# Routing-weight arithmetic moved from VectorE to GpSimd, with the VectorE prologue and the scale-batch schedule retimed

A Trainium2 kernel in raw Bass, reviewed for correctness before it was run.

## The reference

~~~python
import numpy as np
import jax
import jax.numpy as jnp
def _softmax(x, axis=-1):
    return jax.nn.softmax(x, axis=axis)
def _gelu(x):
    return jax.nn.gelu(x, approximate=True)
def _silu(x):
    return jax.nn.silu(x)
def _sigmoid(x):
    return jax.nn.sigmoid(x)
def _layernorm(x, axis=-1, eps=1e-05):
    m = jnp.mean(x, axis=axis, keepdims=True)
    v = jnp.var(x, axis=axis, keepdims=True)
    return (x - m) / jnp.sqrt(v + eps)
def _scatter_add(tgt, idx, src, axis=0):
    return tgt.at[idx].add(src)
def _segment_sum(src, seg, n):
    return jax.ops.segment_sum(src, seg, n)
kernel_name = 'mk_cond_resid_d1_seqx_r8_198ce9'
def setup_inputs(seed: int=0):
    np.random.seed(seed)
    _w = jnp.asarray
    def _rec_inputs():
        import jax
        import jax.numpy as jnp
        _rk = jax.random.key(seed)
        x = 7.22e-05 + 1 * jax.random.normal(jax.random.fold_in(_rk, 1), (32, 128, 128), jnp.float32)
        _lenS = 128 - jax.random.randint(jax.random.fold_in(_rk, 7), (32,), 0, max(1, 128 // 4) + 1, jnp.int32)
        _lenS2 = 128 - jax.random.randint(jax.random.fold_in(_rk, 8), (32,), 0, max(1, 128 // 4) + 1, jnp.int32)
        cond_8 = -0.104238 + 1.01173 * jax.random.normal(jax.random.fold_in(_rk, 11), (32, 8), jnp.float32)
        return (x, cond_8)
    x, cond_8 = _rec_inputs()
    def _L0_cond_setup():
        import jax, jax.numpy as jnp
        import numpy as np
        TOP_K = 2
        NUM_MOE_LAYERS = 12
        def _gemma_mlp(x, gate_w, up_w, down_w):
            g = jnp.einsum('bsh,hi->bsi', x, gate_w)
            u = jnp.einsum('bsh,hi->bsi', x, up_w)
            return jnp.einsum('bsi,ih->bsh', jax.nn.gelu(g, approximate=True) * u, down_w)
        key = jax.random.key(seed)
        ks = jax.random.split(key, 8)
        B, S, H, I, E = (32, 32, 128, 512, 8)
        std = 0.02
        return {'x': jax.random.normal(ks[0], (B, S, H), jnp.float32), 'router_logits': jax.random.normal(ks[1], (B, E), jnp.float32), 'skill_gate': jax.random.normal(ks[2], (E, H, I), jnp.float32) * std, 'skill_up': jax.random.normal(ks[3], (E, H, I), jnp.float32) * std, 'skill_down': jax.random.normal(ks[4], (E, I, H), jnp.float32) * std, 'shared_gate': jax.random.normal(ks[5], (H, I), jnp.float32) * std, 'shared_up': jax.random.normal(ks[6], (H, I), jnp.float32) * std, 'shared_down': jax.random.normal(ks[7], (I, H), jnp.float32) * std}
    _L0_cond_all = _L0_cond_setup()
    _L0_cond_in = {k: v for k, v in _L0_cond_all.items() if k in ('skill_gate', 'skill_up', 'skill_down', 'shared_gate', 'shared_up', 'shared_down')}
    del _L0_cond_all
    return {'x': x, 'cond_8': cond_8, 'L0_cond_skill_gate': _L0_cond_in['skill_gate'], 'L0_cond_skill_up': _L0_cond_in['skill_up'], 'L0_cond_skill_down': _L0_cond_in['skill_down'], 'L0_cond_shared_gate': _L0_cond_in['shared_gate'], 'L0_cond_shared_up': _L0_cond_in['shared_up'], 'L0_cond_shared_down': _L0_cond_in['shared_down']}
def reference(x, cond_8, L0_cond_skill_gate, L0_cond_skill_up, L0_cond_skill_down, L0_cond_shared_gate, L0_cond_shared_up, L0_cond_shared_down):
    import jax
    import jax.numpy as jnp
    def _L0_cond_ref(x, router_logits, skill_gate, skill_up, skill_down, shared_gate, shared_up, shared_down):
        import jax, jax.numpy as jnp
        import numpy as np
        TOP_K = 2
        NUM_MOE_LAYERS = 12
        def _gemma_mlp(x, gate_w, up_w, down_w):
            g = jnp.einsum('bsh,hi->bsi', x, gate_w)
            u = jnp.einsum('bsh,hi->bsi', x, up_w)
            return jnp.einsum('bsi,ih->bsh', jax.nn.gelu(g, approximate=True) * u, down_w)
        B = x.shape[0]
        E = skill_gate.shape[0]
        rw = jax.nn.softmax(router_logits.astype(jnp.float32), axis=-1)
        w, sel = jax.lax.top_k(rw, TOP_K)
        w = w / w.sum(axis=-1, keepdims=True)
        w = w.astype(x.dtype)
        scale = 1.0 / NUM_MOE_LAYERS
        w = scale * w + (1.0 - scale) * jax.lax.stop_gradient(w)
        dense_w = jnp.zeros((B, E), x.dtype).at[jnp.arange(B)[:, None], sel].add(w)
        def step(acc, params):
            g, u, d, we = params
            return (acc + we[:, None, None] * _gemma_mlp(x, g, u, d), None)
        out, _ = jax.lax.scan(step, jnp.zeros_like(x), (skill_gate, skill_up, skill_down, dense_w.T))
        out = out + _gemma_mlp(x, shared_gate, shared_up, shared_down)
        return out
    x = x + _L0_cond_ref(x, cond_8, L0_cond_skill_gate, L0_cond_skill_up, L0_cond_skill_down, L0_cond_shared_gate, L0_cond_shared_up, L0_cond_shared_down)
    return x
_drawn_inputs = setup_inputs
def setup_inputs(seed=0):
    import zlib
    import numpy as np
    out = dict(_drawn_inputs(seed))
    spreads = {}
    factors = {'cond_8': 7.115,
     'L0_cond_skill_gate': 6.409,
     'L0_cond_skill_up': 6.323,
     'L0_cond_skill_down': 6.326,
     'L0_cond_shared_gate': 4.734,
     'L0_cond_shared_up': 4.652,
     'L0_cond_shared_down': 4.649}
    for name, (base, spread) in spreads.items():
        noise = np.random.default_rng([zlib.crc32(name.encode()), seed]).standard_normal(out[name].shape)
        drawn = base * np.exp(spread * noise) if base else spread * noise
        out[name] = jnp.asarray(drawn.astype(out[name].dtype))
    for name, factor in factors.items():
        out[name] = (out[name] * factor).astype(out[name].dtype)
    return out
~~~

## The kernel before

This version passed the check below.

~~~python
from contextlib import ExitStack
import concourse.bass as bass
from concourse import mybir
ALU = mybir.AluOpType
ACT = mybir.ActivationFunctionType
AX = mybir.AxisListType
F32 = mybir.dt.float32
F16 = mybir.dt.float16
BF16 = mybir.dt.bfloat16
I32 = mybir.dt.int32
U32 = mybir.dt.uint32
P = 128
TOP_K = 2
NUM_MOE_LAYERS = 12
EXP_MASK = 0x3F800000
SCALE_FIELD = 204
INV_FIELD = 254 - SCALE_FIELD
ONE_EXP = float(2 ** 23)
HIDDEN_SHIFT = float(2.0 ** -43)
NORM_FLOOR = float(2.0 ** -40)
ROW_FLOOR = NORM_FLOOR / P
def build(nc, xT, cond, skills, shared, outT):
    B, E = cond.shape
    H = xT.shape[0]
    S = xT.shape[1] // B
    W = shared.shape[1]
    I = W // 3
    C = I // P
    GR = 512 // S
    G = B // GR
    GN = GR * S
    assert H == P and S == P and I == GN and C == 4 and G == 8 and E == 8
    GATE, UP, DOWN = 0, 1, 2
    SH = G * C
    SK = B * TOP_K
    STEPS = SH + SK
    LAG = 6
    NH = LAG + 1
    N32 = 4
    XF, XA = 2, 5
    NG = 3
    ctx = ExitStack()
    with ctx:
        def sb(name, shape, dt):
            return ctx.enter_context(nc.sbuf_tensor(name, shape, dt))
        def ps(name, shape, dt=F32):
            return ctx.enter_context(nc.psum_tensor(name, shape, dt))
        def sem(name):
            return ctx.enter_context(nc.semaphore(name))
        xT32 = sb("xT32", [P, B * S], F32)
        x2 = sb("x2", [P, B, 2, S], F16)
        wsh32 = sb("wsh32", [P, W], F32)
        wsh = sb("wsh", [P, 3, 2, I], F16)
        wsk32 = sb("wsk32", [P, 3 * E * I], F32)
        wsk = sb("wsk", [P, 3 * 2 * E * I], F16)
        gel = sb("gel", [P, NG, GN], F32)
        h32 = sb("h32", [P, N32, GN], F32)
        h2 = sb("h2", [P, NH, C, 2, S], F16)
        zeros = sb("zeros", [P, GN], BF16)
        ones = sb("ones", [P, P], BF16)
        ident = sb("ident", [P, P], F32)
        parts = sb("parts", [P, E // 2], F32)
        floor = sb("floor", [P, 3 + XF], BF16)
        diag = sb("diag", [P, P], BF16)
        DC, GC, UC, XC, KC = 0, 1, 2, 3, 3 + G
        NS = 6 + G
        n_all = sb("n_all", [P, NS], F32)
        top = sb("top", [P, NS], F32)
        top2 = sb("top2", [P, NS], BF16)
        e_bits = sb("e_bits", [P, NS], U32)
        s_bits = sb("s_bits", [P, NS], I32)
        i_bits = sb("i_bits", [P, NS], I32)
        sc = s_bits[:, :].bitcast(F32)
        inv = i_bits[:, :].bitcast(F32)
        sh_gate = sb("sh_gate", [P, G], F32)
        sh_factor = sb("sh_factor", [P, G], F32)
        sh_inv = sb("sh_inv", [P, G], F32)
        sk_gate = sb("sk_gate", [P, G], F32)
        sk_factor = sb("sk_factor", [P, B, TOP_K], F32)
        sk_inv = sb("sk_inv", [P, G], F32)
        up_inv = sb("up_inv", [P, 1], F32)
        tmp_g = sb("tmp_g", [P, G], F32)
        tmp_k = sb("tmp_k", [P, 2, G], F32)
        logits = sb("logits", [B, E], F32)
        neg_max = sb("neg_max", [B, 1], F32)
        expv = sb("expv", [B, E], F32)
        expsum = sb("expsum", [B, 1], F32)
        rsum = sb("rsum", [B, 1], F32)
        probs = sb("probs", [B, E], F32)
        top_v = sb("top_v", [B, 8], F32)
        top_i = sb("top_i", [B, 8], U32)
        pair = sb("pair", [B, 1], F32)
        rpair = sb("rpair", [B, 1], F32)
        w_raw = sb("w_raw", [B, TOP_K], F32)
        w_live = sb("w_live", [B, TOP_K], F32)
        route = sb("route", [B, 2 * TOP_K], F32)
        warm = sb("warm", [B, 2], F32)
        ones32 = sb("ones32", [B, P], F32)
        spread = sb("spread", [B, B, 2 * TOP_K], F32)
        wexp = sb("wexp", [P, B, TOP_K], F32)
        PER_WORD = 2 * GR
        digit = sb("digit", [1, G, PER_WORD], F32)
        digits = sb("digits", [1, G, PER_WORD], F32)
        words_f = sb("words_f", [1, G], F32)
        words = sb("words", [1, G], I32)
        g_ps = [ps(f"g_ps{k}", [P, GN]) for k in range(2)]
        u_ps = [ps(f"u_ps{k}", [P, GN]) for k in range(2)]
        o_ps = [ps(f"o_ps{k}", [P, GN]) for k in range(2)]
        n_ps = [ps(f"n_ps{k}", [P, GN]) for k in range(2)]
        cond_in = sem("cond_in")
        x_in = [sem(f"x_in{n}") for n in range(4)]
        sh_in = [sem(f"sh_in{q}") for q in range(3)]
        sk_in = [sem(f"sk_in{q}") for q in range(3)]
        zeros_ok = sem("zeros_ok")
        zeroed = sem("zeroed")
        consts = sem("consts")
        r_negmax = sem("r_negmax")
        r_exp = sem("r_exp")
        r_step = sem("r_step")
        r_spread = sem("r_spread")
        r_routed = sem("r_routed")
        r_wexp = sem("r_wexp")
        r_words = sem("r_words")
        top_ok = sem("top_ok")
        part_ok = sem("part_ok")
        gram_ok = sem("gram_ok")
        diag_ok = sem("diag_ok")
        norm_ok = sem("norm_ok")
        n_red = sem("n_red")
        s_step = sem("s_step")
        scaled = sem("scaled")
        t_step = sem("t_step")
        tab_sh = sem("tab_sh")
        tab_sk = sem("tab_sk")
        x_hi_ok = sem("x_hi_ok")
        x_lo_ok = sem("x_lo_ok")
        sh_hi_ok = sem("sh_hi_ok")
        sh_lo_ok = sem("sh_lo_ok")
        sk_hi_ok = sem("sk_hi_ok")
        sk_lo_ok = sem("sk_lo_ok")
        g_ready = sem("g_ready")
        u_ready = sem("u_ready")
        gelu_ok = sem("gelu_ok")
        h_ok = sem("h_ok")
        hi_ok = sem("hi_ok")
        first_down = sem("first_down")
        lo_ok = sem("lo_ok")
        group_done = sem("group_done")
        row_done = sem("row_done")
        group_added = sem("group_added")
        row_added = sem("row_added")
        stored = sem("stored")
        FIRST, X_NEXT, K_GATE, X_REST, K_UP, K_DOWN = range(6)
        K_OF = (K_GATE, K_UP, K_DOWN)
        GRAMS = (K_UP, K_DOWN)
        COLS = [(DC, XC + XF), (XC + XF, XC + XA), (KC, KC + 1), (XC + XA, XC + G), (KC + 1, KC + 2), (KC + 2, KC + 3)]
        def group(t):
            return t // C
        TOP_AT = {1: (2,), 3: (3, 4), 10: (5,), 11: (6,), 12: (7,)}
        TOP_OF = {FIRST: 3 + XF, X_NEXT: 3 + XA, X_REST: 4 + G, K_GATE: 4 + XA}
        PART_AT = {5: (GATE, 0), 6: (GATE, 1), 7: (GATE, 2), 8: (GATE, 3)}
        K_STEPS = {K_UP: 9, K_DOWN: 16}
        MASK_AT = {3: X_NEXT, 8: K_GATE, 12: X_REST, 14: K_UP, 20: K_DOWN}
        SPREAD_AT = {4: X_NEXT, 10: K_GATE, 14: X_REST, 16: K_UP, 22: K_DOWN}
        ROUTE_AT = 6
        ROUTED_AT = 11
        TABLE_AT = {4: X_NEXT, 15: X_REST}
        SKILL_TABLES_AT = 24
        X_AT = {3: 0, 5: 2, 8: 3, 12: 4, 16: 5, 20: 6, 24: 7}
        X_NTH = {1: 1} | {j: n + 2 for n, j in enumerate(X_AT.values())}
        EG = 2
        PIECES = {11 + 2 * n: n for n in range(3 * E // EG)}
        def lag(t):
            return 3 if t < 12 else 4 if t < 18 else 5 if t < 24 else LAG
        def down_of(t):
            return t - lag(t)
        def x_part(j, part):
            return x2[:, j * GR:(j + 1) * GR, part, :]
        def x_full(j):
            return xT32[:, j * GN:(j + 1) * GN].rearrange("p (r s) -> p r s", r=GR)
        def piece_of(n):
            kind, g = divmod(n, E // EG)
            w = EG * I
            a = (kind * E // EG + g) * w
            hi, lo = ((2 * kind + part) * E * I + g * w for part in range(2))
            return kind, wsk32[:, a:a + w], wsk[:, hi:hi + w], wsk[:, lo:lo + w]
        wsk_bytes = wsk[:, :].bitcast(mybir.dt.uint8)
        def high_bits(ap):
            return ap.bitcast(BF16).rearrange("p (n two) -> p n two", two=2)[:, :, 1]
        def hidden_hi(t):
            return h2[:, t % NH, :, 0, :]
        def hidden_lo(t):
            return h2[:, t % NH, :, 1, :]
        def hidden_full(t):
            return h32[:, t % N32, :].rearrange("p (c s) -> p c s", c=C)
        block = ctx.enter_context(nc.Block())
        @block.sync
        def _(sp):
            sp.dma_start(logits[:, :], cond).then_inc(cond_in, 16)
            for q in (GATE, UP, DOWN):
                sp.dma_start(wsh32[:, q * I:(q + 1) * I], shared[:, q * I:(q + 1) * I]).then_inc(sh_in[q], 16)
            for n, (a, b) in enumerate(((1, XF), (XF, XA), (XA, G))):
                sp.dma_start(xT32[:, a * GN:b * GN], xT[:, a * GN:b * GN]).then_inc(x_in[1 + n], 16)
            for q in (GATE, UP, DOWN):
                sp.dma_start(wsk32[:, q * E * I:(q + 1) * E * I], skills[:, q * E * I:(q + 1) * E * I]).then_inc(sk_in[q], 16)
            for j in range(G - 1):
                sp.wait_ge(row_added, GR * (j + 1))
                sp.dma_start(outT[:, j * GN:(j + 1) * GN], xT32[:, j * GN:(j + 1) * GN]).then_inc(stored, 16)
            for a, b in ((B - GR, B - 1), (B - 1, B)):
                sp.wait_ge(row_added, b)
                sp.dma_start(outT[:, a * S:b * S], xT32[:, a * S:b * S]).then_inc(stored, 16)
            sp.wait_ge(stored, 16 * (G + 1))
        @block.gpsimd
        def _(pool):
            nc.gpsimd.memset(zeros[:, :], 0.0).then_inc(zeros_ok, 1)
            nc.gpsimd.memset(ones32[:, :], 1.0).then_inc(consts, 1)
            nc.gpsimd.memset(ones[:, :], 1.0).then_inc(consts, 1)
            nc.gpsimd.memset(floor[:, :], ROW_FLOOR).then_inc(consts, 1)
            nc.gpsimd.memset(ident[:, :], 0.0).then_inc(zeroed, 1)
            pool.wait_ge(zeroed, 1)
            nc.gpsimd.affine_select(out=ident[:, :], in_=ident[:, :], compare_op=ALU.not_equal, fill=1.0, base=0,
                                    pattern=[[-1, P]], channel_multiplier=1).then_inc(consts, 1)
            for m in range(PER_WORD):
                last = nc.gpsimd.memset(digit[:, :, m], float(8 ** m))
            last.then_inc(consts, 1)
            def shared_tables(n):
                a, b = (0 if n == FIRST else COLS[n][0] - XC), COLS[n][1] - XC
                nth = (FIRST, X_NEXT, X_REST).index(n) + 1
                pool.wait_ge(scaled, n + 1)
                if n == FIRST:
                    nc.gpsimd.tensor_scalar(up_inv[:, :], inv[:, UC:UC + 1], 1.0 / HIDDEN_SHIFT, None, ALU.mult).then_inc(t_step, 1)
                nc.gpsimd.tensor_scalar(sh_factor[:, a:b], sc[:, XC + a:XC + b], HIDDEN_SHIFT, sc[:, GC:GC + 1], ALU.mult, ALU.mult)
                nc.gpsimd.tensor_scalar(sh_gate[:, a:b], inv[:, XC + a:XC + b], inv[:, GC:GC + 1], None, ALU.mult)
                pool.wait_ge(t_step, nth)
                nc.gpsimd.tensor_scalar(tmp_g[:, a:b], inv[:, XC + a:XC + b], up_inv[:, 0:1], inv[:, DC:DC + 1],
                                        ALU.mult, ALU.mult).then_inc(t_step, 1)
                pool.wait_ge(t_step, nth + 1)
                nc.gpsimd.tensor_tensor(sh_inv[:, a:b], tmp_g[:, a:b], sh_gate[:, a:b], ALU.mult).then_inc(tab_sh, 1)
            def skill_tables():
                ix, sx = inv[:, XC:XC + G], sc[:, XC:XC + G]
                pool.wait_ge(scaled, K_DOWN + 1)
                nc.gpsimd.tensor_scalar(tmp_k[:, 0, :], sx, HIDDEN_SHIFT, sc[:, KC:KC + 1], ALU.mult, ALU.mult)
                nc.gpsimd.tensor_scalar(tmp_k[:, 1, :], ix, inv[:, KC + 1:KC + 2], 1.0 / HIDDEN_SHIFT, ALU.mult, ALU.mult)
                nc.gpsimd.tensor_scalar(sk_gate[:, :], ix, inv[:, KC:KC + 1], inv[:, KC + 2:KC + 3], ALU.mult, ALU.mult).then_inc(t_step, 1)
                pool.wait_ge(t_step, 5)
                nc.gpsimd.tensor_tensor(sk_inv[:, :], tmp_k[:, 1, :], sk_gate[:, :], ALU.mult).then_inc(t_step, 1)
                pool.wait_ge(t_step, 6)
                nc.gpsimd.tensor_scalar(sk_gate[:, :], ix, inv[:, KC:KC + 1], None, ALU.mult)
                pool.wait_ge(r_wexp, 1)
                nc.gpsimd.tensor_tensor(sk_factor[:, :, :].rearrange("p (j r) k -> p j (r k)", r=GR),
                                        tmp_k[:, 0, :].unsqueeze(2).broadcast_to([P, G, GR * TOP_K]),
                                        wexp[:, :, :].rearrange("p (j r) k -> p j (r k)", r=GR), ALU.mult).then_inc(tab_sk, 1)
            shared_tables(FIRST)
            for t in range(C, STEPS):
                pool.wait_ge(hi_ok, t - C + 1)
                if t in X_AT:
                    pool.wait_ge(x_lo_ok, X_NTH[X_AT[t]])
                if t in PIECES:
                    pool.wait_ge(sk_lo_ok, PIECES[t] + 1)
                nc.gpsimd.tensor_tensor(hidden_lo(t), hidden_full(t), hidden_hi(t), ALU.subtract).then_inc(lo_ok, 1)
                if t in TABLE_AT:
                    shared_tables(TABLE_AT[t])
                if t == SKILL_TABLES_AT:
                    skill_tables()
        @block.scalar
        def _(act):
            act.dma_start(xT32[:, 0:GN], xT[:, 0:GN]).then_inc(x_in[0], 16)
            act.wait_ge(consts, 1)
            nc.scalar.activation(warm[:, 0:1], ones32[:, 0:1], ACT.Exp)
            act.wait_ge(r_negmax, 1)
            act.wait_ge(cond_in, 16)
            nc.scalar.activation(expv[:, :], logits[:, :], ACT.Exp, bias=neg_max[:, 0:1],
                                 accum_out=expsum[:, :]).then_inc(r_exp, 1)
            nc.scalar.activation(warm[:, 1:2], ones32[:, 0:1], ACT.Gelu_apprx_tanh)
            def shared_high(q):
                col = (GC, UC, DC)[q]
                nc.scalar.activation(wsh[:, q, 0, :], wsh32[:, q * I:(q + 1) * I], ACT.Copy,
                                     scale=sc[:, col:col + 1]).then_inc(sh_hi_ok, 1)
            def gelu(t):
                act.wait_ge(g_ready, t + 1)
                if t < C:
                    scale = 1.0
                elif t < SH:
                    scale = sh_gate[:, group(t):group(t) + 1]
                else:
                    scale = sk_gate[:, (t - SH) // 8:(t - SH) // 8 + 1]
                nc.scalar.activation(gel[:, t % NG, :], g_ps[t % 2][:, :], ACT.Gelu_apprx_tanh,
                                     scale=scale).then_inc(gelu_ok, 1)
            def cast(t):
                act.wait_ge(h_ok, t + 1)
                nc.scalar.copy(hidden_hi(t), hidden_full(t)).then_inc(hi_ok, 1)
            def x_high(j):
                act.wait_ge(scaled, (FIRST if j < XF else X_NEXT if j < XA else X_REST) + 1)
                nc.scalar.activation(x_part(j, 0), x_full(j), ACT.Copy, scale=sc[:, XC + j:XC + j + 1]).then_inc(x_hi_ok, 1)
            def skill_high(n):
                kind, w, hi, _ = piece_of(n)
                act.wait_ge(scaled, K_OF[kind] + 1)
                nc.scalar.activation(hi, w, ACT.Copy, scale=sc[:, KC + kind:KC + kind + 1]).then_inc(sk_hi_ok, 1)
            for t in range(STEPS):
                if t == C:
                    act.wait_ge(tab_sh, 1)
                if t == 2 * C:
                    act.wait_ge(tab_sh, 2)
                if t == XA * C:
                    act.wait_ge(tab_sh, 3)
                if t == SH:
                    act.wait_ge(tab_sk, 1)
                gelu(t)
                if t == 2:
                    act.wait_ge(scaled, FIRST + 1)
                    shared_high(GATE)
                    x_high(1)
                    shared_high(UP)
                if t == 3:
                    shared_high(DOWN)
                if t > C:
                    cast(t - 1)
                if t in X_AT:
                    x_high(X_AT[t])
                if t in PIECES:
                    skill_high(PIECES[t])
            cast(STEPS - 1)
        @block.vector
        def _(dve):
            def tops(col, src):
                nc.vector.tensor_reduce(top[:, col:col + 1], src, AX.X, ALU.max, apply_absolute_value=True).then_inc(top_ok, 1)
            def top_shared(q):
                dve.wait_ge(sh_in[q], 16)
                tops((GC, UC, DC)[q], wsh32[:, q * I:(q + 1) * I])
            def top_x(j):
                dve.wait_ge(x_in[0 if j == 0 else 1 if j < XF else 2 if j < XA else 3], 16)
                tops(XC + j, xT32[:, j * GN:(j + 1) * GN])
            def part_top(kind, n):
                if n == 0:
                    dve.wait_ge(sk_in[kind], 16)
                nc.vector.tensor_reduce(parts[:, n:n + 1], wsk32[:, (kind * E + 2 * n) * I:(kind * E + 2 * n + 2) * I],
                                        AX.X, ALU.max, apply_absolute_value=True).then_inc(part_ok, 1)
            def mask(n):
                a, b = COLS[n]
                if n in K_OF and n not in GRAMS:
                    kind = K_OF.index(n)
                    dve.wait_ge(part_ok, E // 2)
                    tops(KC + kind, parts[:, :])
                if n not in GRAMS:
                    dve.wait_ge(top_ok, TOP_OF[n])
                    nc.vector.tensor_tensor(top2[:, a:b], top[:, a:b], top[:, a:b], ALU.mult).then_inc(diag_ok, 1)
                else:
                    dve.wait_ge(gram_ok, GRAMS.index(n) + 1)
                    nc.vector.scalar_tensor_tensor(out=diag[:, :], in0=n_ps[0][:, 0:P], scalar=NORM_FLOOR,
                                                   in1=ident[:, :], op0=ALU.add, op1=ALU.mult).then_inc(diag_ok, 1)
            def scales(n):
                a, b = COLS[n]
                dve.wait_ge(norm_ok, n + 1)
                norm = n_ps[1][:, 0:b - a]
                if n in GRAMS:
                    norm = n_all[:, a:b]
                    nc.vector.tensor_reduce(norm, n_ps[1][:, 0:P], AX.X, ALU.max).then_inc(n_red, 1)
                    dve.wait_ge(n_red, GRAMS.index(n) + 1)
                nc.vector.tensor_scalar(e_bits[:, a:b], norm.bitcast(U32), 1, EXP_MASK,
                                        ALU.logical_shift_right, ALU.bitwise_and).then_inc(s_step, 1)
                dve.wait_ge(s_step, n + 1)
                nc.vector.tensor_scalar(i_bits[:, a:b], e_bits[:, a:b], 1.0, INV_FIELD * ONE_EXP, ALU.mult, ALU.add)
                nc.vector.tensor_scalar(s_bits[:, a:b], e_bits[:, a:b], -1.0, SCALE_FIELD * ONE_EXP,
                                        ALU.mult, ALU.add).then_inc(scaled, 1)
                dve.wait_ge(scaled, n + 1)
            def x_low(j):
                dve.wait_ge(x_hi_ok, X_NTH[j])
                nc.vector.scalar_tensor_tensor(out=x_part(j, 1), in0=x_full(j), scalar=sc[:, XC + j:XC + j + 1],
                                               in1=x_part(j, 0), op0=ALU.mult, op1=ALU.subtract).then_inc(x_lo_ok, 1)
            def skill_low(n):
                kind, w, hi, lo = piece_of(n)
                dve.wait_ge(sk_hi_ok, n + 1)
                nc.vector.scalar_tensor_tensor(out=lo, in0=w, scalar=sc[:, KC + kind:KC + kind + 1], in1=hi,
                                               op0=ALU.mult, op1=ALU.subtract).then_inc(sk_lo_ok, 1)
            def shared_low(q, n):
                col = (GC, UC, DC)[q]
                dve.wait_ge(sh_hi_ok, n)
                nc.vector.scalar_tensor_tensor(out=wsh[:, q, 1, :], in0=wsh32[:, q * I:(q + 1) * I],
                                               scalar=sc[:, col:col + 1], in1=wsh[:, q, 0, :],
                                               op0=ALU.mult, op1=ALU.subtract).then_inc(sh_lo_ok, 1)
            def hidden(t):
                if t == C:
                    dve.wait_ge(tab_sh, 1)
                if t == XF * C:
                    dve.wait_ge(tab_sh, 2)
                if t == XA * C:
                    dve.wait_ge(tab_sh, 3)
                if t == SH:
                    dve.wait_ge(tab_sk, 1)
                dve.wait_ge(gelu_ok, t + 1)
                dve.wait_ge(u_ready, t + 1)
                if t < C:
                    nc.vector.tensor_tensor(h32[:, t % N32, :], gel[:, t % NG, :], u_ps[t % 2][:, :], ALU.mult).then_inc(h_ok, 1)
                    return
                if t - N32 < C:
                    dve.wait_ge(first_down, t - N32 + 1)
                else:
                    dve.wait_ge(lo_ok, t - N32 - C + 1)
                if t < SH:
                    factor = sh_factor[:, group(t):group(t) + 1]
                else:
                    b, k = divmod(t - SH, TOP_K)
                    factor = sk_factor[:, b, k:k + 1]
                nc.vector.scalar_tensor_tensor(out=h32[:, t % N32, :], in0=gel[:, t % NG, :], scalar=factor,
                                               in1=u_ps[t % 2][:, :], op0=ALU.mult, op1=ALU.mult).then_inc(h_ok, 1)
            def add_group(n):
                j = group(n * C)
                cols = xT32[:, j * GN:(j + 1) * GN]
                if n == 0:
                    dve.wait_ge(first_down, C)
                else:
                    dve.wait_ge(group_done, n)
                scale = 1.0 if n == 0 else sh_inv[:, j:j + 1]
                nc.vector.scalar_tensor_tensor(out=cols, in0=o_ps[n % 2][:, :], scalar=scale, in1=cols,
                                               op0=ALU.mult, op1=ALU.add).then_inc(group_added, 1)
            def add_row(b):
                cols = xT32[:, b * S:(b + 1) * S]
                dve.wait_ge(row_done, b + 1)
                dve.wait_ge(group_added, 1 + b // GR)
                nc.vector.scalar_tensor_tensor(out=cols, in0=o_ps[b % 2][:, 0:S], scalar=sk_inv[:, b // GR:b // GR + 1],
                                               in1=cols, op0=ALU.mult, op1=ALU.add).then_inc(row_added, 1)
            def probabilities():
                dve.wait_ge(r_exp, 1)
                nc.vector.reciprocal(rsum[:, :], expsum[:, :]).then_inc(r_step, 1)
                dve.wait_ge(r_step, 1)
                nc.vector.tensor_scalar(probs[:, :], expv[:, :], rsum[:, 0:1], None, ALU.mult).then_inc(r_step, 1)
                dve.wait_ge(r_step, 2)
                nc.vector.max(top_v[:, :], probs[:, :]).then_inc(r_step, 1)
                dve.wait_ge(r_step, 3)
                nc.vector.max_index(top_i[:, :], top_v[:, :], probs[:, :]).then_inc(r_step, 1)
                nc.vector.tensor_tensor(pair[:, :], top_v[:, 0:1], top_v[:, 1:2], ALU.add).then_inc(r_step, 1)
            def routing_weights():
                dve.wait_ge(r_step, 5)
                nc.vector.tensor_copy(route[:, TOP_K:], top_i[:, 0:TOP_K]).then_inc(r_step, 1)
                nc.vector.reciprocal(rpair[:, :], pair[:, :]).then_inc(r_step, 1)
                dve.wait_ge(r_step, 7)
                nc.vector.tensor_scalar(w_raw[:, :], top_v[:, 0:TOP_K], rpair[:, 0:1], None, ALU.mult).then_inc(r_step, 1)
                dve.wait_ge(r_step, 8)
                nc.vector.tensor_scalar(w_live[:, :], w_raw[:, :], 1.0 / NUM_MOE_LAYERS, None, ALU.mult).then_inc(r_step, 1)
                dve.wait_ge(r_step, 9)
                nc.vector.scalar_tensor_tensor(out=route[:, 0:TOP_K], in0=w_raw[:, :], scalar=1.0 - 1.0 / NUM_MOE_LAYERS,
                                               in1=w_live[:, :], op0=ALU.mult, op1=ALU.add).then_inc(r_step, 1)
            def routing_spread():
                dve.wait_ge(r_step, 10)
                for q in range(2 * TOP_K):
                    nc.vector.tensor_scalar(spread[:, :, q], ident[0:B, 0:B], route[:, q:q + 1], None, ALU.mult).then_inc(r_spread, 1)
            def routed_tables():
                routed = n_ps[1][:, P:P + 2 * TOP_K * B].rearrange("p (b q) -> p b q", b=B)
                dve.wait_ge(r_routed, 1)
                nc.vector.tensor_copy(wexp[:, :, :], routed[:, :, 0:TOP_K]).then_inc(r_wexp, 1)
                nc.vector.tensor_tensor(digits[:, :, :].rearrange("p j (r k) -> p (j r) k", k=TOP_K), routed[0:1, :, TOP_K:],
                                        digit[:, :, :].rearrange("p j (r k) -> p (j r) k", k=TOP_K), ALU.mult).then_inc(r_words, 1)
                dve.wait_ge(r_words, 1)
                nc.vector.tensor_reduce(words_f[:, :], digits[:, :, :], AX.X, ALU.add).then_inc(r_words, 1)
                dve.wait_ge(r_words, 2)
                nc.vector.tensor_copy(words[:, :], words_f[:, :]).then_inc(r_words, 1)
            dve.wait_ge(cond_in, 16)
            nc.vector.tensor_reduce(neg_max[:, :], logits[:, :], AX.X, ALU.max, negate=True).then_inc(r_negmax, 1)
            dve.wait_ge(consts, 5)
            probabilities()
            for q in (GATE, UP, DOWN):
                top_shared(q)
            top_x(0)
            top_x(1)
            mask(FIRST)
            for t in range(STEPS):
                hidden(t)
                if t - 1 in X_AT:
                    x_low(X_AT[t - 1])
                if t - 1 in PIECES:
                    skill_low(PIECES[t - 1])
                if t == 0:
                    scales(FIRST)
                if t in PART_AT:
                    part_top(*PART_AT[t])
                if t in TOP_AT:
                    for j in TOP_AT[t]:
                        top_x(j)
                if t == 2:
                    shared_low(GATE, 1)
                    x_low(1)
                    shared_low(UP, 2)
                if t == C:
                    shared_low(DOWN, 3)
                if t in SPREAD_AT:
                    scales(SPREAD_AT[t])
                if t in MASK_AT:
                    mask(MASK_AT[t])
                if t == C - 1:
                    routing_weights()
                    routing_spread()
                if t == ROUTED_AT:
                    routed_tables()
                if t == 7:
                    add_group(0)
                n, c = divmod(down_of(t - 1), C)
                if c == C - 1 and 1 <= n < G and down_of(t - 1) != down_of(t - 2):
                    add_group(n)
                b, k = divmod(t - SH - LAG - 1, TOP_K)
                if k == TOP_K - 1 and b >= 0:
                    add_row(b)
            for b in range((STEPS - SH - LAG - 1) // TOP_K, B):
                add_row(b)
        @block.tensor
        def _(pe):
            def keep_warm(n):
                for _ in range(n):
                    nc.tensor.matmul(g_ps[1][:, :], zeros[:, 0:P], zeros[:, :], start=True, stop=True)
            def gram(out, src, start):
                n = src.shape[1] // P
                for i in range(n):
                    block_ap = high_bits(src[:, i * P:(i + 1) * P])
                    last = nc.tensor.matmul(out, block_ap, block_ap, start=(start and i == 0), stop=(i == n - 1),
                                            skip_group_check=True)
                return last
            def spread_norms(n):
                a, b = COLS[n]
                pe.wait_ge(diag_ok, n + 1)
                if n not in GRAMS:
                    sums = n_ps[1][:, 0:b - a]
                    nc.tensor.matmul(sums, ones[:, :], floor[:, 0:b - a], start=True, stop=False)
                    nc.tensor.matmul(sums, ones[:, :], top2[:, a:b], start=False, stop=True).then_inc(norm_ok, 1)
                else:
                    nc.tensor.matmul(n_ps[1][:, 0:P], ones[:, :], diag[:, :], start=True, stop=True).then_inc(norm_ok, 1)
            def gate_up_first(c, q):
                out = (g_ps, u_ps)[q][c % 2][:, :]
                if c >= 2:
                    pe.wait_ge(gelu_ok if q == GATE else h_ok, c - 1)
                nc.tensor.matmul(out, wsh32[:, q * I + c * P:q * I + (c + 1) * P], xT32[:, 0:GN],
                                 start=True, stop=True).then_inc((g_ready, u_ready)[q], 1)
            def down_first(c):
                pe.wait_ge(h_ok, c + 1)
                nc.tensor.matmul(o_ps[0][:, :], wsh32[:, DOWN * I + c * P:DOWN * I + (c + 1) * P],
                                 h32[:, c % N32, :], start=(c == 0), stop=(c == C - 1)).then_inc(first_down, 1)
            def half_shared(t, q):
                j, c = group(t), t % C
                xh, xl = x_part(j, 0), x_part(j, 1)
                out = (g_ps, u_ps)[q][t % 2][:, :].rearrange("p (r s) -> p r s", r=GR)
                w_hi, w_lo = (wsh[:, q, part, c * P:(c + 1) * P] for part in range(2))
                pe.wait_ge(gelu_ok if q == GATE else h_ok, t - 1)
                if t == C:
                    pe.wait_ge(sh_lo_ok, q + 1)
                if c == 0 and q == GATE:
                    pe.wait_ge(x_lo_ok, X_NTH[j])
                nc.tensor.matmul(out, w_hi, xh, start=True, stop=False)
                nc.tensor.matmul(out, w_hi, xl, start=False, stop=False)
                nc.tensor.matmul(out, w_lo, xh, start=False, stop=True).then_inc((g_ready, u_ready)[q], 1)
            def down_shared(t):
                n, c = divmod(t, C)
                out = o_ps[n % 2][:, :].rearrange("p (r s) -> p r s", r=GR)
                w_hi, w_lo = (wsh[:, DOWN, part, c * P:(c + 1) * P] for part in range(2))
                if t == C:
                    pe.wait_ge(sh_lo_ok, DOWN + 1)
                if c == 0 and n >= 2:
                    pe.wait_ge(group_added, n - 1)
                pe.wait_ge(lo_ok, t - C + 1)
                nc.tensor.matmul(out, w_hi, hidden_hi(t), start=(c == 0), stop=False)
                nc.tensor.matmul(out, w_hi, hidden_lo(t), start=False, stop=False)
                last = nc.tensor.matmul(out, w_lo, hidden_hi(t), start=False, stop=(c == C - 1))
                if c == C - 1:
                    last.then_inc(group_done, 1)
            def weights(at, kind, part, c):
                return wsk_bytes[:, bass.ds(at + 2 * ((2 * kind + part) * E * I + c * P), 2 * P)].bitcast(F16)
            def half_skill(t, kind, at):
                b = (t - SH) // TOP_K
                xh, xl = x2[:, b, 0, :], x2[:, b, 1, :]
                w_hi, w_lo = ([weights(at, kind, part, c) for c in range(C)] for part in range(2))
                for ap in w_hi + w_lo:
                    pe.lower_ap(ap, for_matmul_weights=True)
                pe.wait_ge(gelu_ok if kind == GATE else h_ok, t - 1)
                for c in range(C):
                    cols = (g_ps, u_ps)[kind][t % 2][:, c * S:(c + 1) * S]
                    nc.tensor.matmul(cols, w_hi[c], xh, start=True, stop=False)
                    nc.tensor.matmul(cols, w_hi[c], xl, start=False, stop=False)
                    last = nc.tensor.matmul(cols, w_lo[c], xh, start=False, stop=True)
                last.then_inc((g_ready, u_ready)[kind], 1)
            def down_skill(t, at):
                b, k = divmod(t - SH, TOP_K)
                out = o_ps[b % 2][:, 0:S]
                w_hi, w_lo = ([weights(at, DOWN, part, c) for c in range(C)] for part in range(2))
                for ap in w_hi + w_lo:
                    pe.lower_ap(ap, for_matmul_weights=True)
                if k == 0 and b >= 2:
                    pe.wait_ge(row_added, b - 1)
                if k == 0 and b < 2:
                    pe.wait_ge(group_added, G - 1 + b)
                pe.wait_ge(lo_ok, t - C + 1)
                for c in range(C):
                    hi, lo = h2[:, t % NH, c, 0, :], h2[:, t % NH, c, 1, :]
                    nc.tensor.matmul(out, w_hi[c], hi, start=(k == 0 and c == 0), stop=False)
                    nc.tensor.matmul(out, w_hi[c], lo, start=False, stop=False)
                    last = nc.tensor.matmul(out, w_lo[c], hi, start=False, stop=(k == TOP_K - 1 and c == C - 1))
                if k == TOP_K - 1:
                    last.then_inc(row_done, 1)
            pe.wait_ge(zeros_ok, 1)
            keep_warm(8)
            pe.wait_ge(x_in[0], 16)
            pe.wait_ge(sh_in[GATE], 16)
            gate_up_first(0, GATE)
            pe.wait_ge(sh_in[UP], 16)
            gate_up_first(0, UP)
            gate_up_first(1, GATE)
            gate_up_first(1, UP)
            pe.wait_ge(consts, 3)
            spread_norms(FIRST)
            gate_up_first(2, GATE)
            gate_up_first(2, UP)
            pe.wait_ge(sh_in[DOWN], 16)
            down_first(0)
            for t in range(2, SH):
                if t >= C:
                    half_shared(t, GATE)
                    if down_of(t) >= C and down_of(t) != down_of(t - 1):
                        down_shared(down_of(t))
                    if t - C < 2:
                        down_first(t - 2)
                    if t in SPREAD_AT:
                        spread_norms(SPREAD_AT[t])
                    half_shared(t, UP)
                elif t == C - 1:
                    gate_up_first(t, GATE)
                    gate_up_first(t, UP)
                    down_first(1)
                for batch in GRAMS:
                    kind = K_OF.index(batch)
                    n = t - K_STEPS[batch]
                    if 0 <= n < 4:
                        if n == 0:
                            pe.wait_ge(sk_in[kind], 16)
                        if n == 0 and batch == K_DOWN:
                            pe.wait_ge(diag_ok, K_UP + 1)
                        a = (kind * E + 2 * n) * I
                        for half in range(2):
                            last = gram(n_ps[0][:, 0:P], wsk32[:, a + half * I:a + (half + 1) * I], n == 0 and half == 0)
                        if n == 3:
                            last.then_inc(gram_ok, 1)
                if t == ROUTE_AT:
                    pe.wait_ge(r_spread, 2 * TOP_K)
                    pe.wait_ge(s_step, X_NEXT + 1)
                    nc.tensor.matmul(n_ps[1][:, P:P + 2 * TOP_K * B], ones32[:, :], spread[:, :, :].rearrange("p b q -> p (b q)"),
                                     start=True, stop=True).then_inc(r_routed, 1)
            pe.wait_ge(r_words, 3)
            _, word = nc.values_load_multi_w_load_instructions(
                words[0:1, :], engines=[pe.engine], min_val=0, max_val=8 ** PER_WORD - 1,
                skip_runtime_bounds_check_because="eight numbers of 0 to E - 1, three bits each")
            def shifted(t):
                n, m = divmod(t - SH, PER_WORD)
                s = word[n] >> (3 * m)
                pe.lower_val(s)
                return s
            def masked(s):
                e = s & (E - 1)
                pe.lower_val(e)
                return e
            def offset(e):
                a = e * (2 * I)
                pe.lower_val(a)
                return a
            at = {SH: offset(masked(shifted(SH)))}
            for t in range(SH, STEPS):
                if t == SH:
                    pe.wait_ge(sk_lo_ok, 2 * E // EG)
                    pe.wait_ge(x_lo_ok, G)
                more = t + 1 < STEPS
                if more:
                    ahead = shifted(t + 1)
                half_skill(t, GATE, at[t])
                if more:
                    ahead = masked(ahead)
                if more:
                    at[t + 1] = offset(ahead)
                if t - LAG < SH:
                    down_shared(t - LAG)
                else:
                    if t - LAG == SH:
                        pe.wait_ge(sk_lo_ok, 3 * E // EG)
                    down_skill(t - LAG, at[t - LAG])
                half_skill(t, UP, at[t])
            for t in range(STEPS - LAG, STEPS):
                down_skill(t, at[t])
def kernel(x, cond_8, L0_cond_skill_gate, L0_cond_skill_up, L0_cond_skill_down, L0_cond_shared_gate,
           L0_cond_shared_up, L0_cond_shared_down):
    import numpy as np
    import concourse.bacc as bacc
    from concourse.bass_utils import run_bass_kernel_spmd
    x, cond = np.asarray(x), np.ascontiguousarray(cond_8)
    sg, su, sd = np.asarray(L0_cond_skill_gate), np.asarray(L0_cond_skill_up), np.asarray(L0_cond_skill_down)
    hg, hu, hd = np.asarray(L0_cond_shared_gate), np.asarray(L0_cond_shared_up), np.asarray(L0_cond_shared_down)
    B, S, H = x.shape
    E, _, I = sg.shape
    C = I // 128
    xT = np.ascontiguousarray(x.transpose(2, 0, 1).reshape(H, B * S))
    skills = np.ascontiguousarray(np.concatenate(
        [sg.transpose(1, 0, 2).reshape(128, -1), su.transpose(1, 0, 2).reshape(128, -1),
         sd.reshape(E, C, 128, H).transpose(2, 0, 1, 3).reshape(128, -1)], axis=1))
    shared = np.ascontiguousarray(np.concatenate([hg, hu, hd.reshape(C, 128, H).transpose(1, 0, 2).reshape(128, C * H)], axis=1))
    arrays = {"xT": xT, "cond": cond, "skills": skills, "shared": shared}
    nc = bacc.Bacc("TRN2", target_bir_lowering=False, num_devices=1)
    aps = {n: nc.dram_tensor(n, a.shape, mybir.dt.from_np(a.dtype), kind="ExternalInput").ap() for n, a in arrays.items()}
    outT = nc.dram_tensor("outT", xT.shape, F32, kind="ExternalOutput").ap()
    build(nc, aps["xT"], aps["cond"], aps["skills"], aps["shared"], outT)
    got = run_bass_kernel_spmd(nc, [arrays], core_ids=[0]).results[0]["outT"]
    return np.ascontiguousarray(got.reshape(H, B, S).transpose(1, 2, 0))
~~~

## The change

The change takes the small top-2 weight computation and the diagonal spread off the VectorE queue and runs them on GpSimd, which has slack after the first shared tables. VectorE uses the room to finish the low halves of x group 0 and of the shared down weights before `hidden(4)`. The last x-group maxima and their mask also come one step earlier. The K_UP and K_DOWN scale batches and the skill tables come one step later, so that less small work lands in the busy steps.

~~~diff
--- before.py
+++ after.py
@@ -91,8 +91,9 @@
         top_i = sb("top_i", [B, 8], U32)
         pair = sb("pair", [B, 1], F32)
         rpair = sb("rpair", [B, 1], F32)
         w_raw = sb("w_raw", [B, TOP_K], F32)
+        w_rest = sb("w_rest", [B, TOP_K], F32)
         w_live = sb("w_live", [B, TOP_K], F32)
         route = sb("route", [B, 2 * TOP_K], F32)
         warm = sb("warm", [B, 2], F32)
         ones32 = sb("ones32", [B, P], F32)
@@ -116,8 +117,9 @@
         consts = sem("consts")
         r_negmax = sem("r_negmax")
         r_exp = sem("r_exp")
         r_step = sem("r_step")
+        r_weight = sem("r_weight")
         r_spread = sem("r_spread")
         r_routed = sem("r_routed")
         r_wexp = sem("r_wexp")
         r_words = sem("r_words")
@@ -155,18 +157,18 @@
         GRAMS = (K_UP, K_DOWN)
         COLS = [(DC, XC + XF), (XC + XF, XC + XA), (KC, KC + 1), (XC + XA, XC + G), (KC + 1, KC + 2), (KC + 2, KC + 3)]
         def group(t):
             return t // C
-        TOP_AT = {1: (2,), 3: (3, 4), 10: (5,), 11: (6,), 12: (7,)}
+        TOP_AT = {1: (2,), 3: (3, 4), 9: (5,), 10: (6,), 11: (7,)}
         TOP_OF = {FIRST: 3 + XF, X_NEXT: 3 + XA, X_REST: 4 + G, K_GATE: 4 + XA}
         PART_AT = {5: (GATE, 0), 6: (GATE, 1), 7: (GATE, 2), 8: (GATE, 3)}
         K_STEPS = {K_UP: 9, K_DOWN: 16}
-        MASK_AT = {3: X_NEXT, 8: K_GATE, 12: X_REST, 14: K_UP, 20: K_DOWN}
-        SPREAD_AT = {4: X_NEXT, 10: K_GATE, 14: X_REST, 16: K_UP, 22: K_DOWN}
+        MASK_AT = {3: X_NEXT, 8: K_GATE, 11: X_REST, 14: K_UP, 20: K_DOWN}
+        SPREAD_AT = {4: X_NEXT, 10: K_GATE, 14: X_REST, 17: K_UP, 23: K_DOWN}
         ROUTE_AT = 6
         ROUTED_AT = 11
         TABLE_AT = {4: X_NEXT, 15: X_REST}
-        SKILL_TABLES_AT = 24
+        SKILL_TABLES_AT = 25
         X_AT = {3: 0, 5: 2, 8: 3, 12: 4, 16: 5, 20: 6, 24: 7}
         X_NTH = {1: 1} | {j: n + 2 for n, j in enumerate(X_AT.values())}
         EG = 2
         PIECES = {11 + 2 * n: n for n in range(3 * E // EG)}
@@ -249,9 +251,22 @@
                 pool.wait_ge(r_wexp, 1)
                 nc.gpsimd.tensor_tensor(sk_factor[:, :, :].rearrange("p (j r) k -> p j (r k)", r=GR),
                                         tmp_k[:, 0, :].unsqueeze(2).broadcast_to([P, G, GR * TOP_K]),
                                         wexp[:, :, :].rearrange("p (j r) k -> p j (r k)", r=GR), ALU.mult).then_inc(tab_sk, 1)
+            def routing_weights():
+                pool.wait_ge(r_step, 6)
+                nc.gpsimd.tensor_copy(route[:, TOP_K:], top_i[:, 0:TOP_K])
+                nc.gpsimd.tensor_scalar(w_raw[:, :], top_v[:, 0:TOP_K], rpair[:, 0:1], None, ALU.mult).then_inc(r_weight, 1)
+                pool.wait_ge(r_weight, 1)
+                nc.gpsimd.tensor_scalar(w_live[:, :], w_raw[:, :], 1.0 / NUM_MOE_LAYERS, None, ALU.mult)
+                nc.gpsimd.tensor_scalar(w_rest[:, :], w_raw[:, :], 1.0 - 1.0 / NUM_MOE_LAYERS, None, ALU.mult).then_inc(r_weight, 1)
+                pool.wait_ge(r_weight, 2)
+                nc.gpsimd.tensor_tensor(route[:, 0:TOP_K], w_rest[:, :], w_live[:, :], ALU.add).then_inc(r_weight, 1)
+                pool.wait_ge(r_weight, 3)
+                for q in range(2 * TOP_K):
+                    nc.gpsimd.tensor_scalar(spread[:, :, q], ident[0:B, 0:B], route[:, q:q + 1], None, ALU.mult).then_inc(r_spread, 1)
             shared_tables(FIRST)
+            routing_weights()
             for t in range(C, STEPS):
                 pool.wait_ge(hi_ok, t - C + 1)
                 if t in X_AT:
                     pool.wait_ge(x_lo_ok, X_NTH[X_AT[t]])
@@ -428,23 +443,10 @@
                 nc.vector.max(top_v[:, :], probs[:, :]).then_inc(r_step, 1)
                 dve.wait_ge(r_step, 3)
                 nc.vector.max_index(top_i[:, :], top_v[:, :], probs[:, :]).then_inc(r_step, 1)
                 nc.vector.tensor_tensor(pair[:, :], top_v[:, 0:1], top_v[:, 1:2], ALU.add).then_inc(r_step, 1)
-            def routing_weights():
                 dve.wait_ge(r_step, 5)
-                nc.vector.tensor_copy(route[:, TOP_K:], top_i[:, 0:TOP_K]).then_inc(r_step, 1)
                 nc.vector.reciprocal(rpair[:, :], pair[:, :]).then_inc(r_step, 1)
-                dve.wait_ge(r_step, 7)
-                nc.vector.tensor_scalar(w_raw[:, :], top_v[:, 0:TOP_K], rpair[:, 0:1], None, ALU.mult).then_inc(r_step, 1)
-                dve.wait_ge(r_step, 8)
-                nc.vector.tensor_scalar(w_live[:, :], w_raw[:, :], 1.0 / NUM_MOE_LAYERS, None, ALU.mult).then_inc(r_step, 1)
-                dve.wait_ge(r_step, 9)
-                nc.vector.scalar_tensor_tensor(out=route[:, 0:TOP_K], in0=w_raw[:, :], scalar=1.0 - 1.0 / NUM_MOE_LAYERS,
-                                               in1=w_live[:, :], op0=ALU.mult, op1=ALU.add).then_inc(r_step, 1)
-            def routing_spread():
-                dve.wait_ge(r_step, 10)
-                for q in range(2 * TOP_K):
-                    nc.vector.tensor_scalar(spread[:, :, q], ident[0:B, 0:B], route[:, q:q + 1], None, ALU.mult).then_inc(r_spread, 1)
             def routed_tables():
                 routed = n_ps[1][:, P:P + 2 * TOP_K * B].rearrange("p (b q) -> p b q", b=B)
                 dve.wait_ge(r_routed, 1)
                 nc.vector.tensor_copy(wexp[:, :, :], routed[:, :, 0:TOP_K]).then_inc(r_wexp, 1)
@@ -463,10 +465,13 @@
             top_x(0)
             top_x(1)
             mask(FIRST)
             for t in range(STEPS):
+                if t == C:
+                    x_low(0)
+                    shared_low(DOWN, 3)
                 hidden(t)
-                if t - 1 in X_AT:
+                if t - 1 in X_AT and t != C:
                     x_low(X_AT[t - 1])
                 if t - 1 in PIECES:
                     skill_low(PIECES[t - 1])
                 if t == 0:
@@ -479,17 +484,12 @@
                 if t == 2:
                     shared_low(GATE, 1)
                     x_low(1)
                     shared_low(UP, 2)
-                if t == C:
-                    shared_low(DOWN, 3)
                 if t in SPREAD_AT:
                     scales(SPREAD_AT[t])
                 if t in MASK_AT:
                     mask(MASK_AT[t])
-                if t == C - 1:
-                    routing_weights()
-                    routing_spread()
                 if t == ROUTED_AT:
                     routed_tables()
                 if t == 7:
                     add_group(0)
~~~

## The check

The check is the build for the chip, then a run in the instruction-level simulator with its race detector on. The run must end, and the outputs must be finite and agree with the reference within bounds. The ways it can end:

A. it passes
B. a data race: two accesses to the same memory (SBUF, PSUM or DRAM) that nothing orders, a PSUM bank conflict among them
C. a semaphore race: a wait that different increments can meet, or an increment or clear that is not ordered with a wait and can change what the wait sees
D. deadlock or hang: instructions wait on each other for ever, whether the build finds the cycle, the simulator stops, or the run times out
E. NaN or inf turns up in an output or on the way
F. wrong values: finite, but they differ from the reference by more than the check allows
G. a read of memory that was never written or still holds another tile's data, or an access out of bounds
H. the build refuses the kernel: no space, an operand or instruction that the hardware rules do not allow, or a check of the builder such as low-precision accumulation
I. the chip stops the program with an error

## The review, before the run

**Routing on GpSimd.** `probabilities()` now raises `r_step` six times: rsum, probs, max, max_index, pair, rpair. GpSimd waits `r_step >= 6`, so `top_v`, `top_i` and `rpair` are complete. `r_weight` goes 1, 2, 3 and each wait matches. `w_live` and the index copy carry no increment, but a later GpSimd instruction does. `sh_gate` before `sh_inv` already relies on the same pattern. `ident` is covered because VectorE passed `consts >= 5` before raising `r_step`. `r_spread` still reaches 4 for the PE wait. The arithmetic is the same multiply and add in fp32, and one more [32,2] tile and one more semaphore fit.

**Deadlock.** `routing_weights()` needs only early VectorE work, so PE's route matmul at t = 6 cannot wait in a circle. The hoisted `x_low(0)` waits `x_hi_ok >= 2`, which ScalarE raises at its t = 3. That needs `g_ready >= 4`, and PE gets there with `gelu_ok >= 2` and `h_ok >= 1`, both earlier. `shared_low(DOWN, 3)` needs `sh_hi_ok >= 3`, also from ScalarE t = 3. Neither call is issued twice, and `x_lo_ok` and `sh_lo_ok` keep their order.

**Counts after retiming.** `top_ok` is 5 after FIRST, 8 at t = 3, 9 at K_GATE, then 10, 11 and 12 at t = 9, 10, 11. X_REST waits for 12, and `top_x(7)` precedes the mask in t = 11. `diag_ok` and `scaled` keep the batch order. K_UP scales at 17 come before `skill_high(4)` at 19. K_DOWN scales at 23 come before GpSimd's tables at 25 and `skill_high(8)` at 27.

**PSUM `n_ps[0]`.** K_UP grams run at t = 9..12 and their mask at 14. K_DOWN grams wait `diag_ok >= 5`. This is safe.

**PSUM `n_ps[1]`, the place to trust least.** One bank holds the norm columns from 0 and the routed values in columns 128..255. The kernel guards it as a bank: the route matmul waits `pe.wait_ge(s_step, X_NEXT + 1)` although its columns are disjoint from the norms. Each later `spread_norms(n)` is released only by `pe.wait_ge(diag_ok, n + 1)`. That protects earlier VectorE reads only if they precede `mask(n)` in the VectorE stream.

Before the change, `routed_tables()` ran at t = 11 and `mask(X_REST)` at t = 12, so `diag_ok = 4` implied that the routed reads were done. Now `MASK_AT` has `11: X_REST`, and in the loop body `mask(MASK_AT[t])` stands before `if t == ROUTED_AT: routed_tables()`. `diag_ok` reaches 4 first. Only then does VectorE read `routed` from `n_ps[1]`, for `wexp` and for `digits`.

The other waits PE passes before its X_REST matmuls at t = 14 do not cover those reads:
- UP(13) waits `h_ok >= 12`, which is `hidden(11)`, before the mask.
- GATE(14) waits `gelu_ok >= 13`. ScalarE has by then consumed only `h_ok >= 11` through `cast(10)`, and `scaled >= 3`.
- `down_shared(10)` waits `lo_ok >= 7`, which traces back to `hidden(10)`.
- `h_ok >= 13` is waited for only in UP(14), after `spread_norms`.
- `r_words` is waited for only after the shared phase.

So PE's `start=True` matmul into `n_ps[1][:, 0:3]` and VectorE's reads of `n_ps[1][:, 128:256]` are unordered on one bank, in the same quadrants. The Trainium skill's PSUM page says such an overlap collides even at disjoint columns, and that guarding must be by bank and quadrant. About nine matmuls probably keep the two apart in time, but no semaphore does. A detector that works on ordering should report it. One that compares only bytes would let it pass.

**Other `n_ps[1]` pairs.** Scales X_REST (t = 14) precede mask K_UP in the same iteration. Scales K_UP (17) precede mask K_DOWN (20). K_GATE's norm write precedes the routed reads through `norm_ok >= 3`. All are ordered.

Chances: A 0.16, B 0.77, C 0.02, D 0.02, E 0.00, F 0.01, G 0.00, H 0.02, I 0.00.

Forecast: B.

## The result

The version failed with a data race.

~~~text
PsumBankConflict: PSUM bank conflict (core 0): PE WRITE(n_ps1) and the earlier DVE READ(n_ps1) both use PSUM bank 7, partitions 0-31, and nothing orders them: the earlier instruction is DVE instruction #58 and engine PE is only synchronized with DVE instructions through #56. Two engines may not access one 2048-byte PSUM bank within the same 32-partition quadrant at the same time, reads included and whether or not their bytes overlap (here partitions 0-0 on DVE and 0-127 on PE): the bank is one single-ported RAM per partition and the hardware does not arbitrate. On trn2 the NEFF runs to completion and NRT reports TRAINIUM_NC_ERROR_TYPE_PSUM_COLLISION (NRT_EXEC_COMPLETED_WITH_ERR, code 1004), a colliding read can return corrupted data and a colliding Activation or DVE write is mostly dropped; measured for every pairing of a PE write, an Activation read or write and a DVE read or write in one block, clean across quadrants and across banks. Order the two with a semaphore wait, or put them on different banks. (neuron-cc's scheduler fences such pairs, in a pass concourse does not run; Tile serializes the accesses to each PSUM bank.)
Prior Instruction I-915 : DVE TensorTensor out=[dt.float32@digits_set:[[64, 1], [1, 64]]] in=[dt.float32@n_ps1_set+130:[[512, 1], [4, 32], [1, 2]], dt.float32@digit_set:[[64, 1], [1, 64]]] op=AluOpType.mult  update:S[r_words]++1
Current Instruction I-1627 :  PE Matmult wait:S[diag_ok]>=4 out=[dt.float32@n_ps1_set:[[512, 128], [1, 3]]] in=[dt.bfloat16@floor_set:[[5, 128], [1, 3]], dt.bfloat16@ones_set:[[128, 128], [1, 128]]] start_tensor_calc=True stop_tensor_calc=False tile_size=(128, 128) tile_position=(0, 0) 
~~~

## The repair

A later version passed the same check. Against the failing version:

~~~diff
--- before.py
+++ after.py
@@ -165,7 +165,7 @@
         MASK_AT = {3: X_NEXT, 8: K_GATE, 11: X_REST, 14: K_UP, 20: K_DOWN}
         SPREAD_AT = {4: X_NEXT, 10: K_GATE, 14: X_REST, 17: K_UP, 23: K_DOWN}
         ROUTE_AT = 6
-        ROUTED_AT = 11
+        ROUTED_AT = 10
         TABLE_AT = {4: X_NEXT, 15: X_REST}
         SKILL_TABLES_AT = 25
         X_AT = {3: 0, 5: 2, 8: 3, 12: 4, 16: 5, 20: 6, 24: 7}
~~~

## Why

**The fault.** Two table entries decide it: `11: X_REST` in `MASK_AT`, which the change moved from 12, and `ROUTED_AT = 11`, which it left alone. In the VectorE loop, `if t in MASK_AT: mask(MASK_AT[t])` stands before `if t == ROUTED_AT: routed_tables()`. From this change on, both run in trip 11, mask first.

`mask(X_REST)` ends with the multiply into `top2` that raises `diag_ok` to 4. `routed_tables()` then reads `n_ps[1]` twice, once for `wexp` and once for `digits`. On PE, `spread_norms(X_REST)` waits only `pe.wait_ge(diag_ok, n + 1)`, which is 4, and writes `n_ps[1][:, 0:3]`. The signal that frees the bank is therefore raised before these two reads of that bank.

**The tool's numbers.** Counting VectorE instructions from the first `tensor_reduce` as #1:

- The prologue ends with `mask(FIRST)` at #13.
- Trips 0 to 3 end at #27, and trips 4 to 7 at #41, where `add_group(0)` is the last.
- Trip 8 ends at #45, trip 9 at #48 and trip 10 at #53.
- Trip 11 gives `hidden(11)` #54, `top_x(7)` #55, the `top2` multiply #56, the `wexp` copy #57 and the `digits` multiply #58.

This agrees with "DVE instruction #58 and engine PE is only synchronized with DVE instructions through #56". The PE matmul is printed with `wait:S[diag_ok]>=4`, three output columns and `floor` as an operand. That is the first matmul of `spread_norms(X_REST)`.

The bytes are disjoint. PE writes columns 0 to 2, and the read starts at column 130 on partition 0. The rule is per bank and quadrant, so both count as users of bank 7, partitions 0-31. By the same count, the copy #57 is unordered too, although the message names only #58.

Before the change, `routed_tables()` ran in trip 11 and `mask(X_REST)` in trip 12. `diag_ok >= 4` then covered both reads, although nothing in the code says that it must.

**The repair.** Its one line is `ROUTED_AT = 10`. The two reads now run in trip 10, ahead of `mask(X_REST)` in trip 11, so `diag_ok >= 4` covers them again. This is a cure: the existing semaphore really orders the reads before the write, and no check is switched off.

The move opens no new hole on that bank. In trip 10 `scales(K_GATE)` comes first and waits `norm_ok >= 3`, so PE's K_GATE write is finished before the routed reads. `r_routed` comes from PE's step 6, so the earlier wait closes no circle.

The rest of the change plays no part and stays in the passing version: the weights on GpSimd with `r_weight` and `w_rest`, the hoisted `x_low(0)` and `shared_low(DOWN, 3)`, the later K_UP and K_DOWN scales, and `SKILL_TABLES_AT = 25`. The earlier `TOP_AT` steps only let the mask run in trip 11.

Returning X_REST to 12, or putting the `ROUTED_AT` test above the `MASK_AT` test, should order the pair as well. Both are not run.

**Not settled.** The message shows a missing order, not an overlap in time. Whether the two instructions would meet in practice, and whether the failing version's values were right, is not shown.

## On a chip

It could do harm on a chip: the Trainium skill's page "PSUM — Partial Sum Buffer" reports that a TensorE write overlapping a VectorE read in one bank and quadrant raises `PSUM_COLLISION` (status 1004), disjoint columns included, and that colliding reads mostly return wrong data. Here such a read could corrupt routing weights or expert numbers. That needs the two to overlap in time, and no chip run is shown.

## The review in hindsight

The review named the fault and chose the right letter. The deciding step was to ask what releases each PE write to `n_ps[1]`, and to find that `diag_ok` protects earlier VectorE reads "only if they precede `mask(n)` in the VectorE stream". Setting `11: X_REST` against `ROUTED_AT = 11`, and reading the order of the two `if` statements, then gave the reversed pair.

It did not stop at that one wait. It followed `h_ok >= 12`, `gelu_ok >= 13`, `lo_ok >= 7` and `r_words` to see whether another path ordered the reads, and found none. The message's "only synchronized with DVE instructions through #56" confirms this, because #56 is the mask itself.

Its remaining doubt was whether the detector compares only bytes. The message answers it: the rule holds "reads included and whether or not their bytes overlap". The guess that "About nine matmuls probably keep the two apart in time" is not tested by any run shown.

## What to carry to other kernels

When a step is moved within a static schedule, list every semaphore that step raises and ask which earlier reads on the same engine each waiter relied on it to cover. Two steps of one engine that land in the same trip are issued in the order of their places in the loop body, so read those places. For PSUM, do this per bank and quadrant: disjoint columns give no protection between two engines, and the fence must come after the engine's last earlier access, read or write, to any part of that bank and quadrant.
